# A change to a kernel

A Trainium2 kernel in Tile for eight cores. Each change is traced through the code before it is run; then its result is given, and at the end why.

## The inputs

From the reference program:

~~~python
kernel_name = 'mk_adaln_d1_jaxref_r8_d2fa8e'
~~~

The reference program's inputs, by name, type and shape, before any split over the cores:

~~~text
L0_attn_x: bfloat16 [2, 512, 256]
L0_attn_w_qkv: bfloat16 [256, 768]
L0_attn_w_o: bfloat16 [256, 256]
L0_attn_dw1: bfloat16 [256, 1, 4, 128]
L0_attn_qkw: bfloat16 [1, 4, 128, 4, 16]
L0_attn_dd_w: bfloat16 [256, 1, 64]
L0_ffn_router_w: bfloat16 [256, 8]
L0_ffn_gate_w: bfloat16 [8, 256, 256]
L0_ffn_up_w: bfloat16 [8, 256, 256]
L0_ffn_down_w: bfloat16 [8, 256, 256]
L0_ffn_shared_gate_w: bfloat16 [256, 256]
L0_ffn_shared_up_w: bfloat16 [256, 256]
L0_ffn_shared_down_w: bfloat16 [256, 256]
L0_c: bfloat16 [2, 256]
L0_wmod: bfloat16 [256, 1536]
~~~

## The kernel

This version passes the check below.

~~~python
import numpy as np
from concourse import mybir, bass
from concourse.libnrt import PhysicalAddress, get_dma_mask_from_physical, logical_to_physical_core_id
F32 = mybir.dt.float32
F16 = mybir.dt.float16
BF = mybir.dt.bfloat16
U32 = mybir.dt.uint32
ACTF = mybir.ActivationFunctionType
ALU = mybir.AluOpType
AX = mybir.AxisListType
POOL = mybir.EngineType.Pool
NODE = 128
def input_shard_spec():
    return {"L0_attn_x": ("core_a", ("core_b", "hbm"), None), "L0_c": ("core_a", None)}
def peers(arm):
    base = (arm.logical - arm.logical % 8) % NODE
    return arm.logical % 8, [
        logical_to_physical_core_id(base + r, arm.node_id_4, trn_type="TRN2") for r in range(8)
    ]
def send(src_phys, dst_phys, mask, src, dst, sem):
    legal = get_dma_mask_from_physical(src_phys, dst_phys)
    mask &= legal
    pa = PhysicalAddress.from_phys(dst_phys)
    return bass.RemoteDMATransfer(
        dma_engine_mask=mask, srcs=[src], dsts=[bass.Dst(dst, rid=pa.rid, pnc=pa.pnc, write_sem=sem)]
    )
def bc(ap, axis, n):
    u = ap.unsqueeze(axis)
    shape = list(u.shape)
    shape[axis] = n
    return u.to_broadcast(shape)
def kernel(tc, ins, outs):
    nc = tc.nc
    with (
        tc.sbuf_pool(name="sb", bufs=1) as sb,
        tc.sbuf_pool(name="wk", bufs=2) as wk,
        tc.sbuf_pool(name="wk4", bufs=4) as wk4,
        tc.psum_pool(name="ps", bufs=1) as ps,
    ):
        got = [
            sb.tile([128, 4, 768], F16, name="rq"),
            sb.tile([128, 4, 128], F16, name="rA"),
            sb.tile([128, 4, 128], F16, name="rB"),
            sb.tile([128, 4, 256], F16, name="ro"),
            sb.tile([128, 3, 256], BF, name="fin0"),
            sb.tile([128, 4, 256], BF, name="fin1"),
        ]
        zz = sb.tile([128, 512], F16, name="zz")
        ones = sb.tile([128, 128], F32, name="ones")
        nc.gpsimd.memset(ones[:], 1.0)
        nc.vector.memset(got[4][:], 0.0)
        nc.vector.memset(got[5][:, 0:2, :], 0.0)
        nc.gpsimd.memset(got[5][:, 2:4, :], 0.0)
        nc.vector.memset(zz[:], 0.0)
        with tc.collective(replica_groups=[list(range(8))], shared_outs=[t[:] for t in got], sems=6) as cc:
            with tc.manual_schedule():
                body(tc, nc, cc, ins, outs, sb, wk, wk4, ps, got, zz, ones)
def body(tc, nc, cc, ins, outs, sb, wk, wk4, ps, got, zz, ones):
    pe, dve, act, pool, sp = nc.tensor, nc.vector, nc.scalar, nc.gpsimd, nc.sync
    rq, rA, rB, ro, *fin = got
    x, c = ins["L0_attn_x"], ins["L0_c"]
    psL = lambda: ps.tile([128, 512], F32, tag="L", bufs=3, name="psL")
    psU = lambda: ps.tile([128, 512], F32, tag="U", bufs=2, name="psU")
    psO = lambda: ps.tile([128, 512], F32, tag="O", bufs=2, name="psO")
    psM = lambda: ps.tile([128, 512], F32, tag="M", bufs=1, name="psM")
    xt = sb.tile([128, 256], BF, name="xt")
    cT = sb.tile([128, 2], BF, name="cT")
    wmod = sb.tile([128, 2, 1536], BF, name="wmod")
    dw1 = sb.tile([128, 2, 512], BF, name="dw1")
    wqkv = sb.tile([128, 2, 768], BF, name="wqkv")
    qkw = sb.tile([128, 4, 64], BF, name="qkw")
    ddw = sb.tile([128, 2, 64], BF, name="ddw")
    wo = sb.tile([128, 2, 256], BF, name="wo")
    rw = sb.tile([128, 2, 8], BF, name="rw")
    wmv = ins["L0_wmod"][:, :].rearrange("(k p) f -> p k f", p=128)
    sp.dma_start(out=xt[:], in_=x[0])
    with nc.allow_non_contiguous_dma(reason="tiny"):
        act.dma_start(out=cT[:], in_=c[0].rearrange("(k p) -> p k", p=128))
    sp.dma_start(out=wmod[:, :, 0:512], in_=wmv[:, :, 0:512])
    wqv = ins["L0_attn_w_qkv"][:, :].rearrange("(k p) f -> p k f", p=128)
    act.dma_start(out=wqkv[:, :, 0:512], in_=wqv[:, :, 0:512])
    sp.dma_start(out=dw1[:], in_=ins["L0_attn_dw1"][:, :, :, :].rearrange("(k p) g c f -> p k (g c f)", p=128))
    with nc.allow_non_contiguous_dma(reason="small rows"):
        sp.dma_start(out=wqkv[:, :, 512:768], in_=wqv[:, :, 512:768])
        sp.dma_start(out=qkw[:], in_=ins["L0_attn_qkw"][0].rearrange("c k i n -> k c (i n)"))
        sp.dma_start(out=ddw[:], in_=ins["L0_attn_dd_w"][:, 0, :].rearrange("(k p) m -> p k m", p=128))
        sp.dma_start(out=rw[:], in_=ins["L0_ffn_router_w"][:, :].rearrange("(k p) f -> p k f", p=128))
    sp.dma_start(out=wo[:], in_=ins["L0_attn_w_o"][:, :].rearrange("(k p) f -> p k f", p=128))
    sp.dma_start(out=wmod[:, :, 512:1536], in_=wmv[:, :, 512:1536])
    def warm(n, cols=512):
        t = psM()
        for _ in range(n):
            pe.matmul(t[:, 0:cols], lhsT=zz[:, 0:128], rhs=zz[:, 0:cols], start=True, stop=True)
    warm(6)
    mhalf = sb.tile([128, 4], F32, name="mhalf")
    id32 = sb.tile([128, 128], F32, name="id32")
    idf = sb.tile([128, 128], F16, name="idf")
    idb = sb.tile([128, 128], BF, name="idb")
    cm = sb.tile([128, 512], BF, name="cm")
    iot = sb.tile([128, 8], U32, name="iot")
    onef = sb.tile([128, 128], F16, name="onef")
    scr = sb.tile([128, 1], F32, name="scr")
    Sel = sb.tile([128, 8, 128], F16, name="Sel")
    eps = sb.tile([128, 1], F32, name="eps")
    pool.memset(mhalf[:], -0.5)
    pool.memset(eps[:], 1e-5)
    sel = dict(pattern=[[-1, 128]], base=0, channel_multiplier=1)
    pool.affine_select(out=id32[:], in_=ones[:], compare_op=ALU.is_equal, fill=0.0, **sel)
    act.activation(scr[:], ones[:, 0:1], ACTF.Gelu_apprx_tanh)
    pool.memset(cm[:], 0.0)
    pool.affine_select(out=cm[:, 384:512], in_=cm[:, 384:512], compare_op=ALU.is_ge, fill=-1.0e30, **sel)
    pool.iota(iot[:], pattern=[[1, 8]], base=0, channel_multiplier=0, allow_small_or_imprecise_dtypes=True)
    pool.memset(onef[:], 1.0)
    sq = sb.tile([128, 4, 2, 17], F32, name="sq")
    pool.memset(sq[:, :, :, 16:17], 16e-6)
    dve.tensor_copy(idf[:], id32[:])
    dve.tensor_copy(idb[:], id32[:])
    dve.tensor_copy(Sel[:].rearrange("p a (h n) -> p a h n", n=16), bc(idf[:].rearrange("p (n a) -> p a n", n=16), 2, 8))
    def ln_stats(src, nm):
        st = sb.tile([128, 6], F32, name=nm + "st")
        mv = sb.tile([128, 2], F32, name=nm + "mv")
        rs = sb.tile([128, 1], F32, name=nm + "rs")
        dve.bn_stats(st[:], src)
        dve.bn_aggr(mv[:], st[:])
        dve.tensor_scalar(rs[:], mv[:, 1:2], 1e-5, None, ALU.add)
        pool.tensor_tensor(rs[:], rs[:], mhalf[:, 0:1], ALU.pow)
        return mv, rs
    mv1, rs1 = ln_stats(xt[:], "a")
    th = sb.tile([128, 2], F32, name="th")
    ch = sb.tile([128, 2], F32, name="ch")
    s32 = sb.tile([128, 2], F32, name="s32")
    r1 = sb.tile([128, 2], F32, name="r1")
    sp3 = sb.tile([128, 2, 3], BF, name="sp3")
    act.activation(th[:], cT[:], ACTF.Tanh, scale=0.5)
    dve.tensor_scalar(ch[:], cT[:], 0.5, None, ALU.mult)
    dve.scalar_tensor_tensor(s32[:], th[:], 1.0, ch[:], ALU.add, ALU.mult)
    dve.tensor_copy(sp3[:, :, 0], s32[:])
    xn = sb.tile([128, 256], F32, name="xn")
    dve.tensor_sub(sp3[:, :, 1], s32[:], sp3[:, :, 0])
    dve.tensor_scalar(xn[:], xt[:], mv1[:, 0:1], rs1[:], ALU.subtract, ALU.mult)
    dve.tensor_sub(r1[:], s32[:], sp3[:, :, 0])
    dve.tensor_sub(sp3[:, :, 2], r1[:], sp3[:, :, 1])
    modc = sb.tile([128, 12], F32, name="modc")
    pm = psU()
    for blk in range(4):
        for k in range(2):
            pe.matmul(pm[:, blk * 2 : blk * 2 + 2], lhsT=wmod[:, k, blk * 128 : blk * 128 + 128], rhs=sp3[:, k, 0:2],
                      start=k == 0, stop=k == 1)
    ptk = [psL(), psL()]
    for k in range(2):
        pe.transpose(ptk[k][:, 0:128], xn[:, k * 128 : (k + 1) * 128], id32[:])
    dve.tensor_reduce(modc[:, 0:4], pm[:, 0:8].rearrange("p (a b) -> p a b", b=2), AX.X, ALU.add)
    dve.tensor_scalar(modc[:, 2:4], modc[:, 2:4], 1.0, None, ALU.add)
    sa, ca, sb2, cb = modc[:, 0:2], modc[:, 2:4], modc[:, 6:8], modc[:, 8:10]
    wqk = sb.tile([128, 2, 2, 256], BF, name="wqk")
    def reorder(eng, a, k):
        eng.tensor_copy(wqk[:, k, a, :].rearrange("p (h n) -> p h n", n=16),
                        wqkv[:, k, a * 256 : a * 256 + 256].rearrange("p (n h) -> p h n", h=16))
    reorder(pool, 0, 1)
    ddm = sb.tile([128, 512], F16, name="ddm")
    reorder(dve, 0, 0)
    hT = sb.tile([128, 2, 128], F16, name="hT")
    act.activation(hT[:, 0, :], ptk[0][:, 0:128], ACTF.Identity, bias=sa[:, 0:1], scale=ca[:, 0:1])
    dve.tensor_scalar(hT[:, 1, :], ptk[1][:, 0:128], ca[:, 1:2], sa[:, 1:2], ALU.mult, ALU.add)
    reorder(pool, 1, 1)
    pool.memset(ddm[:], 0.0)
    reorder(dve, 1, 0)
    warm(2)
    dwh = sb.tile([128, 4, 128], F16, name="dwh")
    wd = [psU(), psU()]
    pqk = [psO(), psO()]
    def proj(which):
        for j in range(2):
            for k in range(2):
                pe.matmul(pqk[which][:, j * 128 : (j + 1) * 128], lhsT=wqk[:, k, which, 128 * j : 128 * j + 128],
                          rhs=hT[:, k, :], start=k == 0, stop=k == 1)
    def hidden(a, pt):
        for ci in range(2):
            c0 = (2 * a + ci) * 128
            for k in range(2):
                pe.matmul(pt[:, ci * 128 : (ci + 1) * 128], lhsT=dw1[:, k, c0 : c0 + 128], rhs=hT[:, k, :],
                          start=k == 0, stop=k == 1)
    def dyn(a):
        for ci in (2 * a, 2 * a + 1):
            c0 = ci % 2 * 64
            if a == 0:
                pe.matmul(wd[a][:, c0 : c0 + 64], lhsT=dwh[:, ci, :], rhs=qkw[:, ci, :], start=True, stop=True)
            else:
                for i in range(2):
                    pe.matmul(wd[a][:, c0 + i * 16 : c0 + i * 16 + 16], lhsT=dwh[:, ci, :],
                              rhs=qkw[:, ci, i * 16 : i * 16 + 16].rearrange("p (m g) -> p g m", g=4),
                              start=True, stop=True)
                pe.matmul(wd[a][:, c0 + 32 : c0 + 64], lhsT=dwh[:, ci, :], rhs=qkw[:, ci, 32:64], start=True, stop=True)
    pv, ph0, ph1 = psL(), psL(), psL()
    w1 = sb.tile([128, 4, 2, 16], F32, name="w1")
    w2 = sb.tile([128, 4, 2, 16], F32, name="w2")
    W = [w[:, 0:128].rearrange("p (c i n) -> p c i n", i=4, n=16) for w in wd]
    dd = sb.tile([128, 2, 2, 16], F32, name="dd")
    pay = sb.tile([128, 768], F16, name="pay")
    pdd = psM()
    proj(0)
    dve.tensor_scalar(pay[:, 0:256], pqk[0][:, 0:256], 0.25, None, ALU.mult)
    hidden(0, ph0)
    act.activation(dwh[:, 0:2, :].rearrange("p a t -> p (a t)"), ph0[:, 0:256], ACTF.Gelu_apprx_tanh)
    proj(1)
    dve.tensor_copy(pay[:, 256:512], pqk[1][:, 0:256])
    for k in range(2):
        pe.matmul(pv[:, 0:256], lhsT=hT[:, k, :], rhs=wqkv[:, k, 512:768].rearrange("p (n h) -> p h n", h=16),
                  start=k == 0, stop=k == 1)
    act.copy(pay[:, 512:768], pv[:, 0:256])
    hidden(1, ph1)
    dyn(0)
    act.activation(w2[:, 0:2], W[0][:, :, 2:4, :], ACTF.Copy, scale=4.0)
    act.activation(dwh[:, 2:4, :].rearrange("p a t -> p (a t)"), ph1[:, 0:256], ACTF.Gelu_apprx_tanh)
    for k in range(2):
        pe.matmul(pdd[:, 0:64], lhsT=hT[:, k, :], rhs=ddw[:, k, :], start=k == 0, stop=k == 1)
    act.activation(dd[:].rearrange("p a b m -> p (a b m)"), pdd[:, 0:64], ACTF.Tanh)
    act.activation(ddm[:, 0:496:33], dd[:, 0, 0, :], ACTF.Copy, bias=1.0)
    act.copy(ddm[:, 16:512:33], dd[:, 0, 1, :])
    act.activation(dd[:, 1, 0, :], dd[:, 1, 0, :], ACTF.Copy, bias=1.0)
    dyn(1)
    act.activation(w2[:, 2:4], W[1][:, :, 2:4, :], ACTF.Copy, scale=4.0)
    warm(9)
    def exchange(i, src, to=(0, 1, 2, 3)):
        for arm in tc.SwitchCoreId([POOL], n=4 * NODE):
            me, phys = peers(arm)
            gg, b = me % 4, me // 4
            w = 16 // len(to)
            cc.remote_dma_fused([
                send(phys[me], phys[b * 4 + j], ((1 << w) - 1) << (w * n), src(j), got[i][:, gg, :], cc.sems[i].sem)
                for n, j in enumerate(to)
            ])
    Am0 = sb.tile([128, 512], F16, name="Am0")
    Am = sb.tile([128, 4, 2, 64], F16, name="Am")
    ss = sb.tile([128, 4, 2], F32, name="ss")
    rr = sb.tile([128, 4, 2], F32, name="rr")
    pr = [[sb.tile([128, 2, 16, 16], F32, name=f"pr{a}{i}") for i in range(2)] for a in range(2)]
    tt = [sb.tile([128, 2, 260], F32, name=f"tt{a}") for a in range(2)]
    def squares(a):
        cs = slice(2 * a, 2 * a + 2)
        dve.tensor_copy(w1[:, cs], W[a][:, :, 0:2, :])
        dve.tensor_mul(sq[:, cs, :, 0:16], w1[:, cs], w1[:, cs])
    def sums(a):
        cs = slice(2 * a, 2 * a + 2)
        dve.tensor_reduce(ss[:, cs], sq[:, cs], AX.X, ALU.add)
    def rpow(a, i=None):
        cs = slice(2 * a, 2 * a + 2)
        if i is None:
            pool.tensor_tensor(rr[:, cs], ss[:, cs], mhalf[:].rearrange("p (a b) -> p a b", a=2), ALU.pow)
        else:
            pool.tensor_tensor(rr[:, cs, i], ss[:, cs, i], mhalf[:, 0:2], ALU.pow)
    def outer(a, i):
        cs = slice(2 * a, 2 * a + 2)
        u1, u2 = w1[:, cs, i, :], w2[:, cs, i, :]
        o_, i_ = (u2, u1) if a == 0 else (u1, u2)
        dve.tensor_mul(pr[a][i][:], bc(o_, 3, 16), bc(i_, 2, 16))
    def mix1(a):
        for ci in range(2):
            act.activation(tt[a][:, ci, 0:256], pr[a][1][:, ci].rearrange("p m n -> p (m n)"), ACTF.Copy,
                           scale=rr[:, 2 * a + ci, 1:2])
            if a == 1:
                dg = tt[a][:, ci, :].rearrange("p (g x) -> p g x", g=4)[:, :, 0:61:20]
                pool.tensor_add(dg, dg, dd[:, a, ci].rearrange("p (m g) -> p g m", g=4))
    def mix0(a):
        for ci in range(2):
            if a == 0:
                out = Am0[:].rearrange("p (n c g) -> p c g n", c=2, g=16)[:, ci]
                shape = lambda t: t.rearrange("p (g n) -> p g n", g=16)
            else:
                out = Am[:, :, ci, :]
                shape = lambda t: t.rearrange("p (g f) -> p g f", g=4)
            dve.scalar_tensor_tensor(out, shape(pr[a][0][:, ci].rearrange("p m n -> p (m n)")), rr[:, 2 * a + ci, 0:1],
                                     shape(tt[a][:, ci, 0:256]), ALU.mult, ALU.add)
    exchange(0, lambda j: pay[:])
    squares(0)
    sums(0)
    rpow(0, 1)
    rpow(0, 0)
    outer(0, 1)
    outer(0, 0)
    mix1(0)
    act.activation(scr[:], ones[:, 0:1], ACTF.Exp)
    pa = [psL(), psL()]
    for j in range(4):
        pe.matmul(pa[j // 2][:, j % 2 * 128 : j % 2 * 128 + 128], lhsT=ddm[:, j:512:4],
                  rhs=idf[:], start=j % 2 == 0, stop=False)
    squares(1)
    mix0(0)
    sums(1)
    rpow(1)
    outer(1, 1)
    AT = sb.tile([128, 4, 128], F16, name="AT")
    for j in range(4):
        pe.matmul(pa[j // 2][:, j % 2 * 128 : j % 2 * 128 + 128], lhsT=Am0[:, j:512:4],
                  rhs=idf[:], start=False, stop=j % 2 == 1)
    pm = psO()
    for blk in range(4, 12):
        for k in range(2):
            pe.matmul(pm[:, blk * 3 : blk * 3 + 3], lhsT=wmod[:, k, blk * 128 : blk * 128 + 128],
                      rhs=sp3[:, k, :], start=k == 0, stop=k == 1)
    warm(5)
    for h in range(2):
        (act.copy, dve.tensor_copy)[h](AT[:, 2 * h : 2 * h + 2].rearrange("p j t -> p (j t)"), pa[h][:, 0:256])
    exchange(1, lambda j: AT[:, j, :])
    mix1(1)
    outer(1, 0)
    dve.tensor_reduce(modc[:, 4:12], pm[:, 12:36].rearrange("p (a b) -> p a b", b=3), AX.X, ALU.add)
    mix0(1)
    dve.tensor_scalar(modc[:, 8:10], modc[:, 8:10], 1.0, None, ALU.add)
    exchange(2, lambda j: Am[:, j].rearrange("p c f -> p (c f)"))
    cc.wait_inc(cc.sems[0], 16, acquire=[rq[:]])
    cc.wait_inc(cc.sems[1], 16, acquire=[rA[:]])
    qT = lambda r, j: rq[:, r, j * 128 : (j + 1) * 128]
    kT = lambda r, j: rq[:, r, 256 + j * 128 : 384 + j * 128]
    kT_ = lambda n, j: rq[:, 0:n, 256 + j * 128 : 384 + j * 128]
    vv = lambda r: rq[:, r, 512:768]
    kx = sb.tile([128, 2, 4, 512], F16, name="kx")
    qx = [sb.tile([128, 2, 4, 128], F16, name=f"qx{r}") for r in range(4)]
    vx = [sb.tile([128, 4, 256], F16, name=f"vx{r}") for r in range(4)]
    op = sb.tile([128, 4, 256], F16, name="op")
    ats = {}
    spread = nc.dram_tensor("spread", [2, 128, 128], F16)
    sp.dma_start(out=spread[:, :, :].rearrange("r p t -> p r t"), in_=rA[:, 0:4:3, :])
    at3 = sb.tile([128, 8, 128], F16, name="at3")
    at0 = sb.tile([128, 2, 128], F16, name="at0")
    sp.dma_start(out=at3[:].rearrange("p a t -> p (a t)"),
                 in_=bc(spread[1].rearrange("(n a) t -> n (a t)", n=16), 0, 8))
    sp.dma_start(out=at0[:].rearrange("p a t -> p (a t)"),
                 in_=bc(spread[0].rearrange("(n a) t -> n (a t)", n=16)[:, 256:512], 0, 8))
    ats[3, 0], ats[3, 1], ats[0, 0, 1] = at3[:, 0:4, :], at3[:, 4:8, :], at0
    def selp(r, ci, ps_=psM, on_dve=False):
        pa = ps_()
        for m in range(4):
            pe.matmul(pa[:, m * 128 : (m + 1) * 128], lhsT=Sel[:, ci * 4 + m, :], rhs=rA[:, r, :],
                      start=True, stop=True)
        at = wk4.tile([128, 4, 128], F16, name="at")
        (dve.tensor_copy if on_dve else act.copy)(at[:].rearrange("p m t -> p (m t)"), pa[:])
        ats[r, ci] = at
    def mult(r, ci, eng1=dve):
        src, dst = ((qT, qx[r][:, :, :, :]), (kT, kx[:, :, :, r * 128 : (r + 1) * 128]))[ci]
        for j in range(2):
            (eng1 if j else dve).tensor_mul(dst[:, j], bc(src(r, j), 1, 4), ats[r, ci][:])
    def buildv(r, n, eng):
        eng.tensor_mul(
            vx[r][:, n, :].rearrange("p (h m) -> p h m", m=16),
            vv(r).rearrange("p (h m) -> p h m", m=16), bc(rB[:, r, 64 + n * 16 : 80 + n * 16], 1, 16))
    def selh(r, ci, h, ps_, on_dve=False):
        pa = ps_()
        for m in range(2):
            pe.matmul(pa[:, m * 128 : (m + 1) * 128], lhsT=Sel[:, ci * 4 + 2 * h + m, :], rhs=rA[:, r, :],
                      start=True, stop=True)
        at = sb.tile([128, 2, 128], F16, tag="ah", bufs=8, name="ah")
        (dve.tensor_copy if on_dve else act.copy)(at[:].rearrange("p m t -> p (m t)"), pa[:, 0:256])
        ats[r, ci, h] = at
    def multh(r, ci, h, split=False):
        hs = slice(2 * h, 2 * h + 2)
        dst = (qx[r][:, :, hs, :], kx[:, :, hs, r * 128 : (r + 1) * 128])[ci]
        src = rq[:, r, ci * 256 : ci * 256 + 256].rearrange("p (j t) -> p j t", j=2)
        at = ats[r, ci, h]
        for eng, js in ((dve, slice(0, 1)), (pool, slice(1, 2))) if split else ((dve, slice(0, 2)),):
            n = js.stop - js.start
            eng.tensor_mul(dst[:, js], bc(src[:, js], 2, 2), bc(at[:], 1, n))
    class Item:
        pass
    plan = [(0, (0, 1), 0), (1, (0, 1), 1), (1, (2, 3), 1)] + [(2, (n,), 2) for n in range(4)]
    plan += [(3, (n,), 3) for n in range(4)] + [(0, (2, 3), 4)]
    part0 = sb.tile([128, 256], F16, name="part0")
    items = []
    for i, (r, hs_, g) in enumerate(plan):
        t = Item()
        t.r, t.hs, t.g, t.na = r, hs_, g, len(hs_)
        t.ext, t.nb, t.w = (r + 1) * 128, r + 1, (r + 1) * 128 * len(hs_)
        t.first = i == 0 or plan[i - 1][2] != g
        t.last = i == len(plan) - 1 or plan[i + 1][2] != g
        items.append(t)
    def logits(t, parts=(0, 1)):
        if 0 in parts:
            t.pl = psL()
        for a, n in enumerate(t.hs):
            c0 = a * t.ext
            for j in range(2) if 0 in parts else ():
                pe.matmul(t.pl[:, c0 : c0 + t.ext], lhsT=qx[t.r][:, j, n, :], rhs=kT_(t.nb, j), start=j == 0, stop=False)
            for j in range(2) if 1 in parts else ():
                pe.matmul(t.pl[:, c0 : c0 + t.ext], lhsT=qT(t.r, j), rhs=kx[:, j, n, 0 : t.ext], start=False, stop=j == 1)
        t.ng = wk4.tile([128, 2], F32, name="ng")
        t.su = wk4.tile([128, 2], F32, name="su")
        t.P = wk4.tile([128, 512], F16, name="P")
    def rowmax(t):
        t.ml = wk4.tile([128, 512], F32, name="ml")
        for a in range(t.na):
            cs = slice(a * t.ext, (a + 1) * t.ext)
            dve.tensor_tensor_reduce(t.ml[:, cs], t.pl[:, cs], cm[:, 512 - t.ext : 512], -1.0, 3.0e38, ALU.add, ALU.min,
                                     t.ng[:, a : a + 1])
    def expo(t):
        for a in range(t.na):
            cs = slice(a * t.ext, (a + 1) * t.ext)
            act.activation(t.P[:, cs], t.ml[:, cs], ACTF.Exp, bias=t.ng[:, a : a + 1], scale=-1.0,
                           accum_out=t.su[:, a : a + 1])
    def diag(t):
        ri = wk4.tile([128, 2], F32, name="ri")
        dve.reciprocal(ri[:, 0 : t.na], t.su[:, 0 : t.na])
        t.dg = wk4.tile([128, 2, 128], F16, name="dg")
        pool.affine_select(out=t.dg[:, 0 : t.na, :], in_=bc(ri[:, 0 : t.na], 2, 128), compare_op=ALU.is_equal,
                           fill=0.0, pattern=[[0, t.na], [-1, 128]], base=0, channel_multiplier=1)
    def transp(t):
        pp = psM()
        for a in range(t.na):
            for b in range(t.nb):
                bs = slice(a * t.ext + b * 128, a * t.ext + (b + 1) * 128)
                pe.matmul(pp[:, bs], lhsT=t.P[:, bs], rhs=t.dg[:, a, :], start=True, stop=True)
        t.PT = wk4.tile([128, 512], F16, name="PT")
        act.copy(t.PT[:, 0 : t.w], pp[:, 0 : t.w])
    def pv_(t, parts=(0, 1)):
        if 0 in parts:
            t.pu = psU()
        if 1 in parts:
            t.o = psO()[:, 0:256] if t.first else items[items.index(t) - 1].o
            if t.g == 4:
                pe.matmul(t.o, lhsT=idf[:], rhs=part0[:], start=True, stop=False)
        for a, n in enumerate(t.hs):
            for b in range(t.nb):
                bs = slice(a * t.ext + b * 128, a * t.ext + (b + 1) * 128)
                if 0 in parts:
                    pe.matmul(t.pu[:, a * 256 : a * 256 + 256], lhsT=t.PT[:, bs], rhs=vv(b), start=b == 0,
                              stop=b == t.nb - 1)
                for j in range(2) if 1 in parts else ():
                    js = slice(j * 128, (j + 1) * 128)
                    pe.matmul(t.o[:, js], lhsT=vx[b][:, n, js], rhs=t.PT[:, bs],
                              start=t.first and a == 0 and b == 0 and j == 0 and t.g != 4, stop=False)
    def zmul(t):
        t.Z = wk4.tile([128, 2, 256], F16, name="Z")
        n0 = t.hs[0]
        for h in ((slice(0, 1), slice(1, 2)) if t.g == 4 else (slice(0, t.na),)):
            n = h.stop - h.start
            dve.tensor_mul(
                t.Z[:, h, :].rearrange("p a (h m) -> p a h m", m=16),
                t.pu[:, h.start * 256 : h.stop * 256].rearrange("p (a h m) -> p a h m", a=n, m=16),
                bc(rB[:, t.r, (n0 + h.start) * 16 : (n0 + h.stop) * 16].rearrange("p (a m) -> p a m", m=16), 2, 16))
        t.zs = [t.Z[:, a, :] for a in range(t.na)]
        if not t.first:
            t.zs = items[items.index(t) - 1].zs + t.zs
        while t.g != 4 and len(t.zs) > 1:
            zs = wk4.tile([128, 256], F16, name="zs")
            dve.tensor_add(zs[:], t.zs[0], t.zs[1])
            t.zs = [zs[:]] + t.zs[2:]
    def zadd(t):
        if not t.last:
            return
        for i, z in enumerate(t.zs):
            for j in range(2):
                js = slice(j * 128, (j + 1) * 128)
                pe.matmul(t.o[:, js], lhsT=z[:, js], rhs=idf[:], start=False, stop=i == len(t.zs) - 1 and j == 1)
        act.copy(part0[:] if t.g == 0 else op[:, t.r, :], t.o)
    gate = sb.tile([128, 2, 2], F32, name="gate")
    gt = sb.tile([128, 2, 2], F32, name="gt")
    wor = sb.tile([128, 2, 256], F16, name="wor")
    woT = sb.tile([128, 2, 256], F16, name="woT")
    gab = sb.tile([128, 256], F32, name="gab")
    rgab = sb.tile([128, 256], F32, name="rgab")
    dgb = sb.tile([128, 2, 128], F16, name="dgb")
    dgr = sb.tile([128, 2, 128], F16, name="dgr")
    rgb = sb.tile([128, 2], F32, name="rgb")
    ga, gb = gate[:, 0, :], gate[:, 1, :]
    def side1():
        raw = modc[:].rearrange("p (a b) -> p a b", a=2)[:, :, 4:6]
        pool.tensor_scalar(gt[:], raw, 0.0, 0.5, ALU.is_ge, ALU.mult)
        pool.tensor_scalar(gate[:], raw, 0.25, None, ALU.max)
        pool.tensor_tensor(gt[:], gt[:], gate[:], ALU.add)
        pool.tensor_scalar(gate[:], raw, -0.25, -0.25, ALU.min, ALU.add)
        pool.tensor_tensor(gate[:], gt[:], gate[:], ALU.add)
    def scale_wo():
        for k in range(2):
            act.activation(wor[:, k, :].rearrange("p (h n) -> p h n", n=16),
                           wo[:, k, :].rearrange("p (n h) -> p h n", h=16), ACTF.Copy, scale=ga[:, k : k + 1])
    def side2():
        dve.reciprocal(rgb[:], gb)
        for k in range(2):
            pool.affine_select(out=dgb[:, k, :], in_=gb[:, k : k + 1].to_broadcast([128, 128]),
                               compare_op=ALU.is_equal, fill=0.0, **sel)
            pool.affine_select(out=dgr[:, k, :], in_=rgb[:, k : k + 1].to_broadcast([128, 128]),
                               compare_op=ALU.is_equal, fill=0.0, **sel)
    def side3():
        pw = psL()
        for j in range(2):
            for k in range(2):
                pe.matmul(pw[:, j * 256 + k * 128 : j * 256 + (k + 1) * 128], lhsT=wor[:, k, 128 * j : 128 * j + 128],
                          rhs=idf[:], start=True, stop=True)
        act.copy(woT[:].rearrange("p a b -> p (a b)"), pw[:])
    def side4():
        pg = psL()
        for k in range(2):
            pe.matmul(pg[:, k * 128 : (k + 1) * 128], lhsT=onef[:], rhs=dgb[:, k, :], start=True, stop=True)
        act.copy(gab[:], pg[:, 0:256])
        pr_ = psL()
        for k in range(2):
            pe.matmul(pr_[:, k * 128 : (k + 1) * 128], lhsT=onef[:], rhs=dgr[:, k, :], start=True, stop=True)
        act.copy(rgab[:], pr_[:, 0:256])
    def front(t):
        logits(t)
        rowmax(t)
        expo(t)
    vq = [(0, 0), (0, 1), (1, 0), (1, 1), (1, 2), (1, 3), (0, 2), (0, 3)] + [(r, n) for r in (2, 3) for n in range(4)]
    def vchunk(k):
        for _ in range(k):
            if vq:
                r, n = vq.pop(0)
                buildv(r, n, pool)
    I = items
    N = len(items)
    selh(0, 0, 0, psU)
    selh(0, 1, 0, psO, on_dve=True)
    selh(1, 0, 0, psU)
    selh(1, 1, 0, psO)
    selh(0, 1, 1, psM)
    selh(1, 0, 1, psL)
    selh(1, 1, 1, psL)
    selp(2, 0, psU)
    multh(0, 0, 0)
    multh(0, 1, 0, True)
    logits(I[0])
    multh(1, 0, 0)
    multh(1, 1, 0, True)
    multh(0, 1, 1)
    rowmax(I[0])
    expo(I[0])
    logits(I[1])
    cc.wait_inc(cc.sems[2], 16, acquire=[rB[:]])
    multh(1, 0, 1)
    vchunk(2)
    selp(2, 1, psO)
    multh(1, 1, 1)
    diag(I[0])
    rowmax(I[1])
    logits(I[2])
    expo(I[1])
    transp(I[0])
    mult(2, 0)
    logits(I[3], (0,))
    pv_(I[0])
    vchunk(2)
    rowmax(I[2])
    diag(I[1])
    expo(I[2])
    transp(I[1])
    mult(2, 1)
    logits(I[3], (1,))
    zmul(I[0])
    vchunk(2)
    diag(I[2])
    rowmax(I[3])
    expo(I[3])
    extra = {
        1: [lambda: mult(3, 0)],
        2: [lambda: mult(3, 1)],
        3: [side1],
        4: [lambda: multh(0, 0, 1)],
        5: [scale_wo],
        7: [side2],
        10: [lambda: exchange(3, lambda j: op[:, j, :], (1, 2))],
    }
    wgu = sb.tile([128, 9, 2, 2, 256], BF, name="wgu")
    wdn = sb.tile([128, 9, 2, 256], BF, name="wdn")
    pool.tensor_copy(wgu[0:1, :, :, :, 0], rA[0:1, 0, 0:36].rearrange("p (a b c) -> p a b c", a=9, b=2))
    pool.tensor_copy(wdn[0:1, :, :, 0], rA[0:1, 0, 0:18].rearrange("p (a b) -> p a b", a=9))
    for j, nm in enumerate(("gate", "up")):
        for k in range(2):
            sp.dma_start(
                out=wgu[:, 0:8, k, j, :],
                in_=ins[f"L0_ffn_{nm}_w"][:, k * 128 : (k + 1) * 128, :].rearrange("e p f -> p e f"),
            )
        sp.dma_start(
            out=wgu[:, 8, :, j, :], in_=ins[f"L0_ffn_shared_{nm}_w"][:, :].rearrange("(k p) f -> p k f", p=128)
        )
    for k in range(2):
        sp.dma_start(
            out=wdn[:, 0:8, k, :],
            in_=ins["L0_ffn_down_w"][:, k * 128 : (k + 1) * 128, :].rearrange("e p f -> p e f"),
        )
    sp.dma_start(out=wdn[:, 8, :, :], in_=ins["L0_ffn_shared_down_w"][:, :].rearrange("(k p) f -> p k f", p=128))
    for i in range(1, N):
        t = I[i]
        if i + 2 < N:
            diag(I[i + 2])
        vchunk(2)
        if i >= 2:
            zmul(I[i - 1])
        if i + 3 < N:
            logits(I[i + 3])
            if i >= 2:
                zadd(I[i - 2])
            rowmax(I[i + 3])
        if i + 1 < N:
            transp(I[i + 1])
        if i + 3 < N:
            expo(I[i + 3])
        if i < N - 2:
            pv_(t)
            if i + 4 >= N:
                zadd(I[i - 1])
        elif i == N - 2:
            pv_(t, (0,))
            zadd(I[i - 1])
        for f in extra.get(i, []):
            f()
    pv_(I[-1], (0,))
    zmul(I[-1])
    for t in I[-2:]:
        pv_(t, (1,))
        zadd(t)
    exchange(3, lambda j: op[:, j, :], (0, 3))
    cc.wait_inc(cc.sems[3], 32, acquire=[ro[:]])
    side3()
    side4()
    act.activation(scr[:], ones[:, 0:1], ACTF.Sqrt)
    py = [psU(), psU()]
    for h in range(2):
        hs = slice(128 * h, 128 * h + 128)
        pe.matmul(py[h][:, 0:128], lhsT=idb[:], rhs=xt[:, hs], start=True, stop=False)
    for h in range(2):
        hs = slice(128 * h, 128 * h + 128)
        for s_ in range(4):
            for j in range(2):
                pe.matmul(py[h][:, 0:128], lhsT=ro[:, s_, j * 128 : (j + 1) * 128], rhs=woT[:, j, hs], start=False,
                          stop=s_ == 3 and j == 1)
    warm(3)
    x2 = sb.tile([128, 256], F32, name="x2")
    x2g = sb.tile([128, 256], F16, name="x2g")
    xc = sb.tile([128, 256], F16, name="xc")
    st2 = sb.tile([128, 2, 6], F32, name="st2")
    mv2 = sb.tile([128, 2], F32, name="mv2")
    rs2 = sb.tile([128, 1], F32, name="rs2")
    drs = sb.tile([128, 128], F16, name="drs")
    for h in range(2):
        dve.bn_stats(st2[:, h, :], py[h][:, 0:128])
    dve.bn_aggr(mv2[:], st2[:].rearrange("p a b -> p (a b)"))
    act.activation(rs2[:], mv2[:, 1:2], ACTF.Sqrt, bias=eps[:], scale=1.0)
    nm2 = sb.tile([128, 1], F32, name="nm2")
    dve.tensor_scalar(nm2[:], mv2[:, 0:1], -1.0, None, ALU.mult)
    dve.tensor_scalar(xc[:, 0:128], py[0][:, 0:128], mv2[:, 0:1], None, ALU.subtract)
    act.activation(xc[:, 128:256], py[1][:, 0:128], ACTF.Identity, bias=nm2[:], scale=1.0)
    dve.reciprocal(rs2[:], rs2[:])
    dve.tensor_scalar(drs[:], idf[:], rs2[:], None, ALU.mult)
    for h in range(2):
        act.copy(x2[:, 128 * h : 128 * h + 128], py[h][:, 0:128])
    pool.tensor_mul(x2g[:], x2[:], rgab[:])
    h2T = sb.tile([128, 2, 128], F16, name="h2T")
    ptk = [psL(), psL()]
    for k in range(2):
        pe.matmul(ptk[k][:, 0:128], lhsT=xc[:, k * 128 : (k + 1) * 128], rhs=drs[:], start=True, stop=True)
    act.activation(h2T[:, 0, :], ptk[0][:, 0:128], ACTF.Identity, bias=sb2[:, 0:1], scale=cb[:, 0:1])
    act.activation(scr[:], ones[:, 0:1], ACTF.Tanh)
    dve.tensor_scalar(h2T[:, 1, :], ptk[1][:, 0:128], cb[:, 1:2], sb2[:, 1:2], ALU.mult, ALU.add)
    warm(1)
    plg = psL()
    for k in range(2):
        pe.matmul(plg[:, 0:8], lhsT=h2T[:, k, :], rhs=rw[:, k, :], start=k == 0, stop=k == 1)
    psh = psO()
    for j in range(2):
        for h in range(2):
            for k in range(2):
                pe.matmul(psh[:, (2 * j + h) * 128 : (2 * j + h + 1) * 128], lhsT=wgu[:, 8, k, j, h * 128 : (h + 1) * 128],
                          rhs=h2T[:, k, :], start=j == h == k == 0, stop=j == h == k == 1)
    mx = sb.tile([128, 8], F32, name="mx")
    ix = sb.tile([128, 8], U32, name="ix")
    oh = sb.tile([128, 8], F16, name="oh")
    sc = sb.tile([128, 1], F32, name="sc")
    sg = sb.tile([128, 1], F16, name="sg")
    dve.max(mx[:], plg[:, 0:8])
    act.activation(sc[:], mx[:, 0:1], ACTF.Tanh, scale=0.5)
    dve.max_index(ix[:], mx[:], plg[:, 0:8])
    dve.tensor_tensor(oh[:], iot[:], ix[:, 0:1].to_broadcast([128, 8]), ALU.is_equal)
    mb = sb.tile([128, 8, 128], F16, name="mb")
    hxe = sb.tile([128, 8, 2, 128], F16, name="hxe")
    pmk = [psL(), psL(), psM(), psL()]
    for q in range(4):
        for e in range(2):
            pe.matmul(pmk[q][:, e * 128 : (e + 1) * 128],
                      lhsT=oh[:, 2 * q + e : 2 * q + e + 1].to_broadcast([128, 128]), rhs=idf[:], start=True, stop=True)
    tsh = sb.tile([128, 256], F32, name="tsh")
    shT = sb.tile([128, 2, 128], F16, name="shT")
    sgb = sb.tile([128, 128], F32, name="sgb")
    sg2 = sb.tile([128, 128], F32, name="sg2")
    flat = lambda t: t[:].rearrange("p a b -> p (a b)")
    for k in range(2):
        dve.tensor_mul(hxe[:, 0:2, k, :], bc(h2T[:, k, :], 1, 2), pmk[0][:, 0:256].rearrange("p (e t) -> p e t", e=2))
    dve.tensor_scalar(sg[:], sc[:], 0.5, 0.5, ALU.mult, ALU.add)
    for q in (1, 2, 3, 0):
        es = slice(2 * q, 2 * q + 2)
        act.copy(mb[:, es, :].rearrange("p e t -> p (e t)"), pmk[q][:, 0:256])
        for k in range(2) if q else ():
            dve.tensor_mul(hxe[:, es, k, :], bc(h2T[:, k, :], 1, 2), mb[:, es, :])
    act.activation(tsh[:], psh[:, 0:256], ACTF.Tanh, scale=0.5)
    dve.scalar_tensor_tensor(tsh[:], tsh[:], 1.0, psh[:, 0:256], ALU.add, ALU.mult)
    dve.scalar_tensor_tensor(flat(shT), tsh[:], 0.5, psh[:, 256:512], ALU.mult, ALU.mult)
    def ffn_in(pt, j, hs, qs):
        for q in qs:
            for k in range(2):
                for e in (2 * q, 2 * q + 1):
                    for h in hs:
                        pe.matmul(pt[h][:, h * 128 : h * 128 + 128], lhsT=wgu[:, e, k, j, h * 128 : (h + 1) * 128],
                                  rhs=hxe[:, e, k, :], start=e == 0 and k == 0 and (h == 0 or pt[0] is not pt[1]),
                                  stop=e == 7 and k == 1 and h == hs[-1])
    gsc = sb.tile([128, 2, 128], F32, name="gsc")
    gs2 = sb.tile([128, 2, 128], F32, name="gs2")
    tse = sb.tile([128, 2, 128], F32, name="tse")
    hse = sb.tile([128, 2, 128], F16, name="hse")
    hxd = sb.tile([128, 2, 8, 128], F16, name="hxd")
    pgt = psU()
    ffn_in([pgt, pgt], 0, (0, 1), (0, 1))
    pss = psM()
    pe.matmul(pss[:, 0:128], lhsT=sg[:, 0:1].to_broadcast([128, 128]), rhs=idf[:], start=True, stop=True)
    act.copy(sgb[:], pss[:, 0:128])
    act.activation(sg2[:], pss[:, 0:128], ACTF.Square, scale=0.5**0.5)
    ffn_in([pgt, pgt], 0, (0, 1), (2, 3))
    for h in range(2):
        hs = slice(h * 128, (h + 1) * 128)
        dve.tensor_mul(gsc[:, h, :], pgt[:, hs], sgb[:])
        act.activation(tse[:, h, :], gsc[:, h, :], ACTF.Tanh, scale=0.5)
        dve.tensor_mul(gs2[:, h, :], pgt[:, hs], sg2[:])
    pup = [psU(), psL()]
    ffn_in(pup, 1, (0,), range(4))
    pf = [psO(), psM()]
    cols = [slice(0, 128), slice(128, 256)]
    for f, cs in zip(pf, cols):
        pe.matmul(f[:, 0:128], lhsT=idf[:], rhs=x2g[:, cs], start=True, stop=False)
        for k in range(2):
            pe.matmul(f[:, 0:128], lhsT=shT[:, k, :], rhs=wdn[:, 8, k, cs], start=False, stop=False)
    ffn_in(pup, 1, (1,), range(4))
    for h in range(2):
        dve.scalar_tensor_tensor(gs2[:, h, :], tse[:, h, :], 1.0, gs2[:, h, :], ALU.add, ALU.mult)
    for h in range(2):
        hs = slice(h * 128, (h + 1) * 128)
        dve.tensor_mul(hse[:, h, :], gs2[:, h, :], pup[h][:, hs])
        for es in (slice(0, 4), slice(4, 8)):
            dve.tensor_mul(hxd[:, h, es, :], bc(hse[:, h, :], 1, 4), mb[:, es, :])
    for k in range(2):
        for f, cs in zip(pf, cols):
            for e in range(8):
                pe.matmul(f[:, 0:128], lhsT=hxd[:, k, e, :], rhs=wdn[:, e, k, cs], start=False, stop=e == 7 and k == 1)
    y = sb.tile([128, 256], BF, name="y")
    for f, cs in zip(pf, cols):
        dve.tensor_mul(y[:, cs], f[:, 0:128], gab[:, cs])
    res = lambda lo, n: outs[0][:, :, :].flatten_outer_dims()[lo * 128 : (lo + n) * 128].rearrange("(r p) d -> p r d", p=128)
    sp.dma_start(out=res(0, 1)[:, 0, :], in_=y[:])
    for arm in tc.SwitchCoreId([POOL], n=4 * NODE):
        me, phys = peers(arm)
        if me == 0:
            cc.wait_inc(cc.sems[4], 48, acquire=[fin[0][:]])
            cc.wait_inc(cc.sems[5], 32, acquire=[fin[1][:]])
        else:
            b = me // 4
            dst = fin[b][:, me - (1, 4)[b], :]
            cc.remote_dma_fused([send(phys[me], phys[0], 0xFFFF, y[:], dst, cc.sems[4 + b].sem)])
    sp.dma_start(out=res(1, 3), in_=fin[0][:])
    act.dma_start(out=res(4, 4), in_=fin[1][:])
~~~

## The check

Each version is built for the chip and then run in the instruction-level simulator with its race detector on. The run must end, and the outputs must be finite and agree with the reference within bounds. A version can fail by a data race, a semaphore race, a deadlock, NaN or inf, wrong values, a read of memory that it has not written, or a refusal by the build. The simulator fills memory that was never written with NaN and refuses most reads of bytes that still belong to an earlier tile. Tile gives a tile its slot at its first write; tiles of one tag take their slots in the order in which the code first writes them, while other ready work may be reordered; a deadlock over slots is found when the kernel is built.

## Change 1, to the kernel above

~~~diff
--- before.py
+++ after.py
@@ -42,15 +42,14 @@
             sb.tile([128, 4, 128], F16, name="rA"),
             sb.tile([128, 4, 128], F16, name="rB"),
             sb.tile([128, 4, 256], F16, name="ro"),
-            sb.tile([128, 3, 256], BF, name="fin0"),
-            sb.tile([128, 4, 256], BF, name="fin1"),
+            sb.tile([128, 4, 256], BF, name="fin0"),
+            sb.tile([128, 3, 256], BF, name="fin1"),
         ]
         zz = sb.tile([128, 512], F16, name="zz")
         ones = sb.tile([128, 128], F32, name="ones")
         nc.gpsimd.memset(ones[:], 1.0)
         nc.vector.memset(got[4][:], 0.0)
-        nc.vector.memset(got[5][:, 0:2, :], 0.0)
-        nc.gpsimd.memset(got[5][:, 2:4, :], 0.0)
+        nc.gpsimd.memset(got[5][:], 0.0)
         nc.vector.memset(zz[:], 0.0)
         with tc.collective(replica_groups=[list(range(8))], shared_outs=[t[:] for t in got], sems=6) as cc:
             with tc.manual_schedule():
@@ -748,8 +747,10 @@
             cc.wait_inc(cc.sems[4], 48, acquire=[fin[0][:]])
             cc.wait_inc(cc.sems[5], 32, acquire=[fin[1][:]])
         else:
-            b = me // 4
-            dst = fin[b][:, me - (1, 4)[b], :]
-            cc.remote_dma_fused([send(phys[me], phys[0], 0xFFFF, y[:], dst, cc.sems[4 + b].sem)])
-    sp.dma_start(out=res(1, 3), in_=fin[0][:])
-    act.dma_start(out=res(4, 4), in_=fin[1][:])
+            late = me in (3, 4, 7)
+            dst = fin[late][:, ((3, 4, 7) if late else (1, 2, 5, 6)).index(me), :]
+            cc.remote_dma_fused([send(phys[me], phys[0], 0xFFFF, y[:], dst, cc.sems[4 + late].sem)])
+    sp.dma_start(out=res(1, 2), in_=fin[0][:, 0:2, :])
+    sp.dma_start(out=res(5, 2), in_=fin[0][:, 2:4, :])
+    sp.dma_start(out=res(3, 2), in_=fin[1][:, 0:2, :])
+    act.dma_start(out=res(7, 1), in_=fin[1][:, 2:3, :])
~~~

### Trace

1. The diff, in order.
 - Hunk 1a: `fin0` grows from `[128, 3, 256]` to `[128, 4, 256]` BF, and `fin1` shrinks from 4 slots to 3. They are `got[4]` and `got[5]`, both in `shared_outs`.
 - Hunk 1b: two memsets of `got[5]` (DVE slots 0:2, Pool slots 2:4) become one Pool memset of the whole tile. The DVE memset of `got[4]` keeps its text.
 - Hunk 2a: senders are regrouped by `late = me in (3, 4, 7)`. Target tile, slot and semaphore `cc.sems[4 + late]` change. The waits 48 and 32 are untouched.
 - Hunk 2b: two stores become four, three on SP and one on ACT.

2. Space. Per partition, `fin0` goes from 3*256*2 = 1536 to 2048 bytes and `fin1` from 2048 to 1536. The sum is unchanged.

3. Are all bytes of both tiles written before a core other than 0 reads them? Those cores run no wait on sems 4 or 5, yet they execute the four stores. `nc.vector.memset(got[4][:], 0.0)` covers all four slots of the larger tile. `nc.gpsimd.memset(got[5][:], 0.0)` covers 3*256 elements. Both are SBUF tiles of BF, which Pool and DVE may write. No byte is left as NaN.

4. Could a remote write into core 0 land before core 0's memset? The memsets stand before `tc.collective`, as the earlier ones did. A sender reaches its final send only after `cc.wait_inc(cc.sems[0], 16, ...)` and the later exchanges. For senders 4, 5, 6 and 7, however, these exchanges involve only their own group of four, so they do not order those senders behind core 0. The entry into the collective on the shared tiles must do that; both tiles are named in `shared_outs` before and after. The Pool part of `got[5]` was already a target of cores 6 and 7, and slots of `got[5]` written by DVE were targets of 4 and 5. Cores 5 and 6 now write `got[4]`, also a listed tile with a memset before the entry. No tile moves outside the listed set.

5. Slots by hand. `late` is a Python bool, since `me` is compared and indexed as an ordinary integer in each arm. `fin[late]` is therefore `fin[0]` or `fin[1]`, and `4 + late` is 4 or 5.
 - me=1: `fin[0]`, index 0, sem 4.
 - me=2: `fin[0]`, index 1, sem 4.
 - me=3: `fin[1]`, index 0, sem 5.
 - me=4: `fin[1]`, index 1, sem 5.
 - me=5: `fin[0]`, index 2, sem 4.
 - me=6: `fin[0]`, index 3, sem 4.
 - me=7: `fin[1]`, index 2, sem 5.
 The conditional inside `((3, 4, 7) if late else (1, 2, 5, 6)).index(me)` is parenthesised, so every lookup succeeds. me=0 never reaches it. No two senders share a slot, and the largest indices, 3 of 4 and 2 of 3, are in bounds.

6. Do the counts still meet the waits? Sem 4 now has four senders against `wait_inc(cc.sems[4], 48)`, and sem 5 three against 32. At 16 each this would be 64 and 48, which would make both waits pass early. In the passing code, though, three senders (1, 2, 3) meet 48 and four senders (4, 5, 6, 7) meet 32. `send` applies `mask &= legal`, so the increment depends on how many engines survive. The exchanges agree: four senders with `w = 4` make 16, and the two calls of `exchange(3, ...)` use `w = 8`, giving four times 8 = 32 at each destination. One per engine in the mask is the rule that fits all these constants, and the Trainium skill's DMA page describes each participating engine's last descriptor posting its own +1.

7. Per-sender values under that rule. A mask has at most 16 bits, so 48 from three senders forces 16 for each of 1, 2 and 3. Cores 4 to 7 total 32. The Trainium skill's architecture overview gives two dies per chip with four cores each, so those four plausibly form the other die, with eight legal engines each. Then sem 4 receives 16 + 16 + 8 + 8 = 48 from cores 1, 2, 5 and 6. Sem 5 receives 16 + 8 + 8 = 32 from 3, 4 and 7. Both equal the waits exactly, so each wait needs every sender. An uneven split of the 32 among 4 to 7 would break this, and the body of `get_dma_mask_from_physical` is left out. The printed lines fix only the sum.

8. Can a wait be met by a different set of increments? Each semaphore is used by one wait, and its full total is required, so no partial set reaches it. Sems 0 to 3 are disjoint from 4 and 5, and `sems=6` still covers index 5. Core 0 waits on 4 and then 5, while senders wait on nothing from core 0 there; no cycle arises.

9. Output rows. `res(1, 2)` takes rows of cores 1 and 2 from `fin[0][:, 0:2]`, holding 1 and 2. `res(5, 2)` takes 5 and 6 from `fin[0][:, 2:4]`, holding 5 and 6. `res(3, 2)` takes 3 and 4 from `fin[1][:, 0:2]`, holding 3 and 4. `res(7, 1)` takes 7 from `fin[1][:, 2:3]`. Row 0 is the `y` store. Blocks 0 to 7 are each written once, with no overlap in DRAM. Shapes are `[128, 2, 256]` three times and `[128, 1, 256]` once, equal on both sides. All are BF plain copies, legal from SP and ACT.

10. Are the new stores ordered after the arrivals? In core 0's arm Pool performs `acquire=[fin[0][:]]` and `acquire=[fin[1][:]]`, each over the whole tile. Every sub-slice read by the four stores lies inside an acquired range. The third SP store reads `fin[1]`, which SP did not read before, but the acquire is attached to the tile and not to a reading engine, so SP receives its own dependency on Pool just as ACT does. Nothing overwrites either tile afterwards.

11. Weighing. Slots, rows, memsets and ordering close. The riskiest access is the transfer from cores 5 and 6 into `fin[0]` under sem 4. It is closed by `cc.wait_inc(cc.sems[4], 48, acquire=[fin[0][:]])` with 16 + 16 + 8 + 8. The residual doubt is an uneven engine mask among cores 4 to 7. The forecast is that the version passes.

Verdict before the run: it passes the check (chance of passing: 88 in 100).

### Result

The version passed the check.

## Why change 1 passed

A near version deadlocked:

~~~text
concourse.bass_interp.DeadlockException: Deadlock detected!
 Core 0 deadlocked waiting for Sem96 (barrier_Pool_Activation_PE_DVE_SP_gather), sem=2 is_ge 4 in instruction I-9502
 Core 0 deadlocked waiting for Sem106 (collective_5_88), sem=32 is_ge 40 in instruction I-16070
~~~

From that version to this one:

~~~diff
--- before.py
+++ after.py
@@ -746,5 +746,5 @@
         if me == 0:
             cc.wait_inc(cc.sems[4], 48, acquire=[fin[0][:]])
-            cc.wait_inc(cc.sems[5], 40, acquire=[fin[1][:]])
+            cc.wait_inc(cc.sems[5], 32, acquire=[fin[1][:]])
         else:
             late = me in (3, 4, 7)
~~~

The likeliest break was the count on `cc.sems[5]`. The regrouping sends cores 3, 4 and 7 there and cores 1, 2, 5 and 6 to `cc.sems[4]`, while the waits stay at 48 and 32. An announced count is only a declaration. Later reads of the acquired buffer wait for it, here the stores from `fin[1]`, and so does the kernel's end; a total above what the senders add is never reached.

The near version differs from this one only in `cc.wait_inc(cc.sems[5], 40, acquire=[fin[1][:]])`. Its message shows `Sem106 (collective_5_88), sem=32 is_ge 40` on core 0: the three senders deliver exactly 32. The other line, a barrier gather at 2 of 4, is likely a consequence. The printed 32 in the passing version equals that delivery.

The unchanged kernel gets 48 on `cc.sems[4]` from cores 1, 2, 3 and 32 on `cc.sems[5]` from cores 4 to 7, 80 in all. With 32 of that now on `cc.sems[5]`, 48 remains for `cc.sems[4]`, equal to its wait. That a wait must not exceed the sum over its senders' masks (`mask &= legal`) is what the message shows; in this kernel a smaller wait would leave an increment that nothing orders before or after it, which the race detector reports.

Slots and rows also match: `fin[0]` holds cores 1, 2, 5, 6 and `fin[1]` holds 3, 4, 7, as the four stores read them.

On a chip. No chip run of this version is shown, and a pass in the simulator leaves that open.

The trace in hindsight. Steps 6 and 7 decided it: one increment per surviving mask engine, giving 16 + 16 + 8 + 8 = 48 and 16 + 8 + 8 = 32. Step 7 rested on a guess about `get_dma_mask_from_physical`, left out; the near run's `sem=32` confirms the sum for cores 3, 4 and 7, though not each core's share.

Step 8's "senders wait on nothing from core 0 there" holds for the final sends, but its "Core 0 waits on 4 and then 5" is wrong, since `cc.wait_inc` executes nothing by default and holds no engine; the later stores wait. Step 10's "Pool performs" the acquire is false for the same reason, and so is "SP receives its own dependency on Pool": each store depends on the count itself. Step 3's "Those cores run no wait on sems 4 or 5" is also wrong for the stores: they stand after the join, so on every core they wait for the largest count over the arms, and the join pads the other arms up to it. Step 4 left the entry ordering to the collective, whose code is not printed; the pass settles it for the simulator only.

To carry over. When remote senders are regrouped between semaphores, add up each sender's increment after `mask &= legal` and compare the sum with each wait's constant, since sender counts alone mislead.
